# A change to a kernel

A Trainium2 kernel in raw Bass. Each change is traced through the code before it is run; then its result is given, and at the end why.

## The inputs

The reference program's inputs, by name, type and shape:

~~~text
x: float32 [4, 512, 128]
ctx_1024: float32 [4, 32, 128]
mask_BxS2_bk0: bool [4, 32]
mask_BxSxS2_if1: int32 [4, 512, 32]
g_xattn: float32 [4]
g_ffn: float32 [4]
L0_xattn_Wq: float32 [128, 128]
L0_xattn_bq: float32 [128]
L0_xattn_Wk: float32 [128, 128]
L0_xattn_bk: float32 [128]
L0_xattn_Wv: float32 [128, 128]
L0_xattn_bv: float32 [128]
L0_xattn_Wo: float32 [128, 128]
L0_xattn_bo: float32 [128]
L0_ffn_weight: float32 [128, 128]
L0_ffn_bias: float32 [128]
L0_ffn_delta_w: float32 [128, 4]
L0_ffn_delta_act: float32 [1]
L1_xattn_Wq: float32 [128, 128]
L1_xattn_bq: float32 [128]
L1_xattn_Wk: float32 [128, 128]
L1_xattn_bk: float32 [128]
L1_xattn_Wv: float32 [128, 128]
L1_xattn_bv: float32 [128]
L1_xattn_Wo: float32 [128, 128]
L1_xattn_bo: float32 [128]
L1_ffn_Wr: float32 [128, 8]
L1_ffn_br: float32 [8]
L1_ffn_W1: float32 [8, 128, 512]
L1_ffn_b1: float32 [8, 512]
L1_ffn_g1: float32 [8, 512]
L1_ffn_be1: float32 [8, 512]
L1_ffn_W2: float32 [8, 512, 128]
L1_ffn_b2: float32 [8, 128]
L1_ffn_g2: float32 [8, 128]
L1_ffn_be2: float32 [8, 128]
L2_xattn_ln1_g: float32 [128]
L2_xattn_ln1_b: float32 [128]
L2_xattn_ln2_g: float32 [128]
L2_xattn_ln2_b: float32 [128]
L2_xattn_Wq: float32 [128, 1024]
L2_xattn_Wkv: float32 [128, 2048]
L2_xattn_Wo: float32 [1024, 128]
L2_ffn_w_ln1: float32 [128]
L2_ffn_Wq: float32 [128, 1024]
L2_ffn_Wkva: float32 [128, 48]
L2_ffn_Wkvb: float32 [16, 512]
L2_ffn_Wo: float32 [1024, 128]
L2_ffn_w_ln2: float32 [128]
L2_ffn_Wgate: float32 [128, 8]
L2_ffn_expert_bias: float32 [8]
L2_ffn_Wg: float32 [8, 128, 64]
L2_ffn_Wu: float32 [8, 128, 64]
L2_ffn_Wd: float32 [8, 64, 128]
L2_ffn_sWg: float32 [1, 128, 64]
L2_ffn_sWu: float32 [1, 128, 64]
L2_ffn_sWd: float32 [1, 64, 128]
L3_xattn_rms_scale: float32 [128]
L3_xattn_q_w: float32 [4, 128, 32]
L3_xattn_kv_w: float32 [2, 1, 128, 32]
L3_xattn_out_w: float32 [4, 32, 128]
L3_ffn_gate_w: float32 [64, 128]
L3_ffn_gate_bias: float32 [64]
L3_ffn_eg_w: float32 [64, 64, 128]
L3_ffn_eu_w: float32 [64, 64, 128]
L3_ffn_ed_w: float32 [64, 128, 64]
L3_ffn_sg_w: float32 [128, 128]
L3_ffn_su_w: float32 [128, 128]
L3_ffn_sd_w: float32 [128, 128]
~~~

## The kernel

This version passes the check below. Parts that the changes do not touch are left out, as marked.

~~~python
import concourse.bass as bass
from concourse import mybir
from collections import namedtuple
from contextlib import ExitStack
from itertools import chain
import numpy as np
FP32 = mybir.dt.float32
BF16 = mybir.dt.bfloat16
I32 = mybir.dt.int32
ALU = mybir.AluOpType
ACT = mybir.ActivationFunctionType
AX = mybir.AxisListType
P = 128
B, S, D = 4, 512, 128
T = S // P
K = 32
NK2 = S + K
E8 = 8
F1 = 512
FC = F1 // P
# ... lines 21 to 23 left out
LAT, ROPE, NOPE = 16, 32, 32
# ... lines 25 to 28 left out
LN_EPS = 1e-5
# ... lines 30 to 36 left out
def record(**fields):
    return namedtuple("Record", fields)(**fields)
def flamingo_kernel(nc, a, at, early_at, out):
    with ExitStack() as ctx:
        sem_sets = ([], [])
        def sems(parity, names, behind=None):
            first = behind.end if behind else 0
            for n in range(len(sem_sets[parity]), first + len(names)):
                sem_sets[parity].append(ctx.enter_context(nc.semaphore(f"{'even' if parity == 0 else 'odd'}_{n}")))
            return record(end=first + len(names), **dict(zip(names, sem_sets[parity][first:])))
# ... lines 47 to 50 left out
        def sb(name, shape, dt=FP32):
            return ctx.enter_context(nc.sbuf_tensor(name, shape, dt))
        psum = ctx.enter_context(nc.psum_tensor("psum", [P, 8 * 512], FP32))
        def bank(i, n=1):
            return psum[:, 512 * i:512 * (i + n)]
        def chained(eng, sem, start=0):
            count = [start]
            def link(instruction):
                count[0] += 1
                instruction.then_inc(sem, 1)
                eng.wait_ge(sem, count[0])
            return link
        def part(region, offset, shape):
            n = int(np.prod(shape[1:]))
            v = region[0:shape[0], offset:offset + n]
            if len(shape) == 3:
                v = v.rearrange("p (a b) -> p a b", a=shape[1])
            if len(shape) == 4:
                v = v.rearrange("p (a b c) -> p a b c", a=shape[1], b=shape[2])
            return v
        ed3_lo, ed3_n = at["ed3"][0], CH3 * 4 * D
        weights = sb("weights", [P, a["weights"].shape[1] - ed3_n])
# ... lines 73 to 75 left out
        region_a = sb("region_a", [P, 5 * H2 * HD2 + PAIRS * NK2])
# ... lines 77 to 95 left out
        lg1, lb1, lg2, lb2 = (resident(n, 1) for n in ("lg1", "lb1", "lg2", "lb2"))
# ... lines 97 to 109 left out
        w1 = part(region_a, 0, [P, E8, F1])
        w2 = part(region_a, E8 * F1, [P, E8 * FC, D + 1])
        ones_col = w2[:, 0, D:D + 1]
        eg3 = part(region_a, 0, [P, CH3, 512])
        eu3 = part(region_a, CH3 * 512, [P, CH3, 512])
        ed3 = part(region_c, 0, [P, CH3 * 4, D])
        gate = sb("gate", [P, 2, 4])
# ... lines 117 to 136 left out
        xs = [sb(f"x{n}", [P, T, D]) for n in range(3)]
# ... lines 138 to 143 left out
        kvcs = sb("kvcs", [P, 2, K])
        work = sb("work", [P, T * D])
        acc = part(work, 0, [P, T, D])
# ... lines 147 to 157 left out
        mv = sb("mv", [P, T, 2])
        rstd = sb("rstd", [P, T])
        rtmp = sb("rtmp", [P, T])
        rstd2 = sb("rstd2", [P, T])
        xn = sb("xn", [P, T, D])
        xnt = sb("xnt", [P, S])
# ... lines 164 to 168 left out
        turned_f = part(region_a, 0, [P, 4, T, S])
        krot = part(region_a, 4 * T * S, [P, S])
        ktt = part(region_a, 5 * H2 * HD2, [P, PAIRS, NK2])
        kvt = sb("kvt", [P, NK2 + K])
        vtok = part(region_a, 0, [P, 5, H2 * HD2])
        aot = part(region_c, 0, [P, PAIRS, S])
        rows2 = sb("rows2", [P, 3 * 2 * NK2])
        prob2 = part(rows2, 0, [P, 3, 2 * NK2])
        turned = sb("turned", [P, 2 * 2 * T * 256])
# ... lines 178 to 200 left out
        rinv = sb("rinv", [P, T * H2])
        latv = sb("latv", [P, T, 2 * LAT])
        y1 = sb("y1", [P, T, D])
# ... lines 204 to 208 left out
        comb = sb("comb", [P, T, E3])
# ... lines 210 to 223 left out
        spread3 = [pt[:, 0, :], pt[:, 1, :], part(ysb_flat, 0, [P, S]), part(ysb_flat, S, [P, S])]
        gate_t = pt[0:E8, 0, :]
        set_m = record(stats=stats, mv=mv, rstd=rstd, rtmp=rtmp, rstd2=rstd2, xn=xn, xnt=xnt, m8=m8, lg=lg, lge=lge, comb=comb,
                       gsum=gsum)
        set_f = record(stats=sb("stats_f", [P, T, 6]), mv=sb("mv_f", [P, T, 2]), rstd=sb("rstd_f", [P, T]),
                       rtmp=sb("rtmp_f", [P, T]), rstd2=sb("rstd2_f", [P, T]), xn=xn_f, xnt=xnt_f, m8=sb("m8_f", [P, T, 8]),
                       lg=sb("lg_f", [P, T, 8]), lge=sb("lge_f", [P, T, 8]), comb=sb("comb_f", [P, T, 8]),
                       gsum=sb("gsum_f", [P, T]))
# ... lines 232 to 257 left out
        w2_centred = nc.dram_tensor("w2_centred", (P, E8 * FC, D + 1), FP32, kind="Internal").ap()
# ... lines 259 to 268 left out
        SETUP = ("front_in", "moe1_in", "w2_in", "early_in", "rest_in", "zeroed", "cleared", "small", "exp2", "wk3", "dve", "act",
# ... lines 270 to 275 left out
            sp.dma_start(weights[:, lo:hi], a["weights"][:, lo:hi]).then_inc(sem, 16)
# ... lines 277 to 440 left out
        NORM = ("stat", "mv", "rstd", "xn", "xt", "xnt")
        LOADS = ("load0", "load1", "load2", "load3")
        def norm_stats(dve, s, src, w, n=0):
            for t in range(T):
                nc.vector.bn_stats(w.stats[:, t, :], src[:, t, :]).then_inc(s.stat, 1)
            for t in range(T):
                dve.wait_ge(s.stat, T * n + t + 1)
                nc.vector.bn_aggr(w.mv[:, t, :], w.stats[:, t, :]).then_inc(s.mv, 1)
        def norm_rstd(pool, s, w, second_eps=None, n=0, start=None):
# ... lines 450 to 458 left out
        def norm_apply(dve, s, steps, w, scale, dst, sem, src):
            dve.wait_ge(s.rstd, steps)
            for t in range(T):
                nc.vector.tensor_scalar(dst[:, t, :], src[:, t, :], w.mv[:, t, 0:1], scale[:, t:t + 1],
                                        ALU.subtract, ALU.mult).then_inc(sem, 1)
        def keep_turning(products, into):
            for _ in range(products):
                nc.tensor.matmul(into, wq2[:, 0:P], wq2[:, 0:512], start=True, stop=True)
        def transpose_tokens(pe, s, src, dst):
            for t in range(T):
# ... lines 469 to 474 stand in the diff
            for t in range(T):
# ... lines 476 to 479 left out
        def top2_finish(dve, link, s, w):
# ... lines 481 to 485 left out
            nc.vector.tensor_tensor(c8, c8, over(w.gsum[:, :], 2, [P, T, 8]), ALU.mult).then_inc(s.comb, 1)
        def gate_parts(dve, link, s, gates, parts, resid):
            link(nc.vector.tensor_copy(parts[0], gates))
# ... lines 489 to 504 stand in the diff
                    if first_loads:
                        first_loads(sp)
                    clear_set(sp, 1 - k % 2)
# ... lines 508 to 523 stand in the diff
                          "sc1_0", "sc1_1", "sc1_2", "sc1_3", "pt1_0", "pt1_1", "v1_0", "pt1_2", "pt1_3", "v1_1")
        def front(s, b, bk):
# ... lines 526 to 778 left out
            def gpsimd(pool):
# ... lines 780 to 804 left out
                for n in range(T + 2):
# ... lines 806 to 810 left out
                    if n >= 2:
                        t = n - 2
                        pool.wait_ge(s.rsum, t + 1)
                        nc.gpsimd.tensor_tensor(heads(t), heads(t), over(red2[:, H1 * t:H1 * (t + 1)], 2, [P, H1, K]),
# ... lines 815 to 829 stand in the diff
# ... lines 830 to 832 left out
            def y_rows(e, t):
                lo = (D + 1) * (t % 2)
                return y_bank(e, t // 2)[:, lo:lo + D + 1]
            def sums(e):
                rows = psum[:, 512 * (3 + 2 * (e % 2)):512 * (5 + 2 * (e % 2))].rearrange("p (h c) -> p h c", h=2)
# ... lines 838 to 841 left out
# ... lines 842 to 848 stand in the diff
                    link(nc.gpsimd.tensor_scalar(hvar[:, 1, :], hvar[:, 1, :], F1 * LN_EPS, F1 * LN_EPS,
                                                 ALU.add, ALU.max))
                    nc.gpsimd.tensor_tensor(hrs[:, :], hvar[:, 1, :], neg_half[:, :], ALU.pow).then_inc(s.hrstd, 1)
# ... lines 852 to 865 left out
                for i in range(E8 + 2):
# ... lines 867 to 875 left out
                    if i >= 2:
# ... lines 877 to 884 stand in the diff
                    act.wait_ge(s.h, FC * e + f + 1)
                    if e >= 2 and f == 0:
                        act.wait_ge(s.y, e - 1)
                    nc.scalar.activation(chunk(hid, e, f), up_bank(FC * e + f), ACT.Relu,
                                         bias=b1_t[:, f, e:e + 1]).then_inc(s.relu, 1)
# ... lines 890 to 895 left out
                for i in range(E8 + 2):
# ... lines 897 to 916 left out
# ... lines 917 to 924 stand in the diff
# ... lines 925 to 990 left out
                dve.wait_ge(s.acc, T * E8)
# ... lines 992 to 1000 stand in the diff
                mm.then_inc(s.logits, 1)
                def turn_gates():
                    pe.wait_ge(s.comb, 1)
# ... lines 1004 to 1057 left out
                keep_turning(12, bank(1))
# ... lines 1059 to 1065 stand in the diff
            steps = units // 2
            last_rows = (xn[:, :, :].rearrange("p t d -> p (t d)"), xnt[:, :])
# ... lines 1068 to 1117 left out
            with nc.Block() as block:
                @block.sync
                def _(sp):
                    clear_set(sp, 1 - k % 2)
# ... lines 1122 to 1128 stand in the diff
                            nc.gpsimd.tensor_tensor(row(u, j), row(u, j), rinv[:, 2 * u + j:2 * u + j + 1].broadcast_to([P, S]),
                                                    ALU.mult).then_inc(s.pn, 1)
# ... lines 1131 to 1133 left out
                    for n in range(steps):
# ... lines 1135 to 1139 left out
                        normalise(2 * n + 1)
                        nc.gpsimd.tensor_tensor(four, four, for_ctx(rinv, n),
# ... lines 1142 to 1150 stand in the diff
                            pe.wait_ge(s.ev_act if kind == "q" else s.ev_dve, n // 2 - 1)
                        nc.tensor.matmul(bank(n % 4), w[:, P * c:P * (c + 1)], kvt[:, 0:S], start=True,
# ... lines 1153 to 1221 left out
                    def add_output(g):
                        pe.wait_ge(s.on, g + 1)
                        if g == 0:
                            pe.wait_ge(s.ex, 2 * (units - 1))
                        for t in range(T):
                            mm = nc.tensor.matmul(bank(0)[:, P * t:P * (t + 1)], aot[:, g, P * t:P * (t + 1)], wo2[:, g, :],
                                                  start=(g == 0 and t == 0), stop=(g == PAIRS - 1), skip_group_check=True)
                        return mm
# ... lines 1230 to 1253 left out
                    for g in range(4, PAIRS):
                        mm = add_output(g)
# ... lines 1256 to 1266 stand in the diff
                                             scale=float(HD2) ** -0.5).then_inc(s.ev_act, 1)
                    def copy_ctx(p, src):
# ... lines 1269 to 1273 left out
                    def exps(u):
                        act.wait_ge(s.mx, u + 1)
                        if u >= 4:
                            act.wait_ge(s.t, 2 * (u - 4) + 2)
                        for j in range(2):
                            nc.scalar.activation(row(u, j), s_bank(u, j), ACT.Exp, bias=nmax[:, 2 * u + j:2 * u + j + 1],
                                                 accum_out=sum_column(u // T, u % T, j)).then_inc(s.ex, 1)
# ... lines 1281 to 1287 left out
                    def copy_heads(p):
                        act.wait_ge(s.oc, p + 1)
                        nc.scalar.activation(aot[:, p, :], bank(7), ACT.Copy).then_inc(s.on, 1)
# ... lines 1291 to 1301 left out
                    for n in range(1, steps + 3):
# ... lines 1303 to 1313 left out
                        if n % 2 == 1 and n // 2 + 1 < PAIRS:
# ... lines 1315 to 1322 stand in the diff
                    dve.wait_ge(s.pq, 2 * PAIRS + 1)
                    for j in range(2):
                        lo = 64 * j
# ... lines 1326 to 1334 left out
                    def row_max(u):
                        dve.wait_ge(s.s, u + 1)
                        link(nc.vector.tensor_reduce(maxima(u // T)[:, both(u), 0], both_scores(u), AX.X, ALU.max, negate=True))
                        nc.vector.tensor_reduce(nmax[:, 2 * u:2 * u + 2], maxima(u // T)[:, both(u), :], AX.X,
                                                ALU.min).then_inc(s.mx, 1)
                    def reciprocals(u):
                        dve.wait_ge(s.ex, 2 * (u + 1))
                        dve.wait_ge(s.cx_exp, u // 2 + 1)
                        link(nc.vector.tensor_reduce(psum_of[:, 2 * u:2 * u + 2], with_sum(u // T)[:, both(u), :], AX.X, ALU.add))
                        nc.vector.reciprocal(rinv[:, 2 * u:2 * u + 2], psum_of[:, 2 * u:2 * u + 2]).then_inc(s.ri, 1)
# ... lines 1345 to 1375 left out
                    dve.wait_ge(s.y, 1)
# ... lines 1377 to 1384 stand in the diff
            LAG = 3
# ... lines 1386 to 1389 left out
                return bank(2 * (u % 2) + j)
# ... lines 1391 to 1410 stand in the diff
                    pool.wait_ge(s.rstd, 2)
                    nc.gpsimd.tensor_scalar(rtmp[:, :], mv[:, :, 1], LN_EPS, None, ALU.add).then_inc(s.rstd, 1)
                    pool.wait_ge(s.rstd, 3)
                    nc.gpsimd.tensor_tensor(rstd[:, :], rtmp[:, :], neg_half[:, :], ALU.pow).then_inc(s.rstd, 1)
                    for n in range(PAIRS + 1):
                        pool.wait_ge(s.sinm, n + 1)
# ... lines 1417 to 1428 stand in the diff
                    transpose_tokens(pe, s, xn, bank(7))
                    pe.wait_ge(s.xnt, 1)
# ... lines 1431 to 1487 left out
                    def add_output(g):
                        pe.wait_ge(s.on, g + 1)
                        if g == 0:
                            pe.wait_ge(s.ex, 2 * (units - 1))
                        for t in range(T):
# ... lines 1493 to 1508 stand in the diff
                    act.wait_ge(s.xt, 1)
                    nc.scalar.activation(xnt[:, :], bank(7), ACT.Copy).then_inc(s.xnt, 1)
# ... lines 1511 to 1513 left out
                    def exps(u):
                        act.wait_ge(s.mx, u + 1)
                        if u >= 4:
                            act.wait_ge(s.ta, u - 3)
                            act.wait_ge(s.tb, u - 3)
                        for j in range(2):
                            nc.scalar.activation(rows_of(u)[:, j, 0:keys(u)], s_bank(u, j)[:, 0:keys(u)], ACT.Exp,
                                                 bias=nmax[:, 2 * u + j:2 * u + j + 1],
                                                 accum_out=psum_of[:, 2 * u + j:2 * u + j + 1]).then_inc(s.ex, 1)
                    def copy_first(u):
                        act.wait_ge(s.ta, u + 1)
                        if u >= 3 * T:
                            act.wait_ge(s.o, (u // T - 3) // 2 + 1)
                        nc.scalar.activation(turned_to(u, 0), bank(4)[:, 0:keys(u)].rearrange("p (k q) -> p k q", q=P),
                                             ACT.Copy).then_inc(s.ca, 1)
# ... lines 1529 to 1546 stand in the diff
                    norm_apply(dve, s, 2, w, w.rstd2, w.xn, s.xn, x)
# ... lines 1548 to 1554 left out
                    def row_max(u):
                        dve.wait_ge(s.s, u + 1)
                        nc.vector.tensor_reduce(nmax[:, 2 * u:2 * u + 2], both_scores(u), AX.X, ALU.max,
                                                negate=True).then_inc(s.mx, 1)
                    def reciprocals(u):
                        dve.wait_ge(s.ex, 2 * (u + 1))
                        nc.vector.reciprocal(rinv[:, 2 * u:2 * u + 2], psum_of[:, 2 * u:2 * u + 2]).then_inc(s.ri, 1)
                    def copy_second(u):
                        dve.wait_ge(s.tb, u + 1)
# ... lines 1564 to 1576 stand in the diff
                                                ALU.subtract, ALU.mult).then_inc(s.y1, 1)
# ... lines 1578 to 1588 left out
        def back(s, b, bk, bk_sum, w):
# ... lines 1590 to 1713 left out
            def vector(dve):
# ... lines 1715 to 1721 left out
                def gated(c):
                    dve.wait_ge(s.taken, made[f"u{c}"])
                    dve.wait_ge(s.made, made[f"sp{c}"])
# ... lines 1725 to 1731 stand in the diff
                for t in range(T):
                    nc.vector.tensor_scalar(w.xn[:, t, :], y1[:, t, :], w.rstd[:, t:t + 1], None, ALU.mult).then_inc(s.xn, 1)
# ... lines 1734 to 1783 left out
                link(nc.vector.reciprocal(rs, mx))
# ... lines 1785 to 1792 stand in the diff
# ... lines 1793 to 1798 left out
                link(nc.gpsimd.tensor_scalar(w.rtmp[:, :], w.rtmp[:, :], LN_EPS, None, ALU.add))
                nc.gpsimd.tensor_tensor(w.rstd[:, :], w.rtmp[:, :], neg_half[:, :], ALU.pow).then_inc(s.rstd, 1)
# ... lines 1801 to 1808 stand in the diff
                if c >= 4:
                    sp.wait_ge(loads[c % 4], 48 * (c // 4))
                lo = ed3_lo + 4 * D * c
                sp.dma_start(eg3[:, c, :], a["eg3"][:, c, :]).then_inc(loads[c % 4], 16)
# ... lines 1813 to 1819 stand in the diff
            sp.wait_ge(s.rows_out, 16)
            for n in range(4 * CH3):
                if n >= 4:
                    sp.wait_ge(s.hc, n - 2)
                for half in range(2):
                    e = 2 * n + half
                    sp.dma_start(spread3[n % 4][64 * half:64 * (half + 1), :],
# ... lines 1827 to 1832 stand in the diff
        def moe_3(s, b):
            x = xs[b % 3]
            w = set_m
            loads = (s.load0, s.load1, s.load2, s.load3)
# ... lines 1837 to 1841 left out
            def gated_at(step):
                return [i for i in range(max(step - 2, 0), min(step + 1, n_items)) if i + gate_lag(i) == step]
# ... lines 1844 to 1852 stand in the diff
                mm.then_inc(s.logits, 1)
# ... lines 1854 to 1877 left out
                for i in range(n_items + 2):
# ... lines 1879 to 1884 left out
                    if i == n_items + 1:
# ... lines 1886 to 1893 stand in the diff
                for i in range(n_items):
# ... lines 1895 to 1900 left out
                    nc.scalar.activation(hsb[:, i % 2, :], bank(i % 2), ACT.Silu).then_inc(s.silu, 1)
# ... lines 1902 to 1909 stand in the diff
# ... lines 1910 to 1952 left out
                nc.vector.scalar_tensor_tensor(out=x[:, :, :], in0=bank(7).rearrange("p (t d) -> p t d", t=T),
# ... lines 1954 to 1960 stand in the diff
        def next_block():
            block_at[0] += 1
            return block_at[0]
        def front_beside_setup(b):
            k = next_block()
            s0 = sems(k % 2, SETUP)
            sf = sems(k % 2, FRONT, s0)
            def sync(sp):
                load_front_weights(sp, s0)
# ... lines 1970 to 2011 stand in the diff
            def sync(sp):
                spread_gates_3(sp, s3)
# ... lines 2014 to 2028 stand in the diff
# ... lines 2029 to 2042 left out
    rows = np.arange(P)
# ... lines 2044 to 2062 left out
    weights, at = packed({
        "ident": np.eye(P, dtype=f32),
        "causal": np.where(rows[:, None] >= rows[None, :], 0.0, -BIG).astype(f32),
        "pick": np.concatenate([np.tile(np.eye(E8, dtype=f32), (3, 1)), np.zeros((P - 3 * E8, E8), f32)]),
        "fold32": np.tile(np.eye(32, dtype=f32), (3, 1)),
        "cos2": np.concatenate([cos2, cos2]).astype(f32), "sin2": np.concatenate([sin2, sin2]).astype(f32),
# ... lines 2069 to 2122 left out
~~~

## The check

Each version is built for the chip and then run in the instruction-level simulator with its race detector on. The run must end, and the outputs must be finite and agree with the reference within bounds. A version can fail by a data race, a semaphore race, a deadlock, NaN or inf, wrong values, a read of memory that it has not written, or a refusal by the build. The simulator fills memory that was never written with NaN and refuses most reads of bytes that still belong to an earlier tile. The race detector takes semaphore waits and drains, with what follows from them, as order. Queue order serves between TensorE's matmuls and transposes, except in the row-tile case below; on another engine it does not order a compute instruction's write after an earlier compute instruction's read, whatever the distance. It also counts as data races, when nothing orders them, two engines on one PSUM bank and 32-partition quadrant, reads included; two matmuls from different row tiles of one tiling mode into one bank and quadrant; and two Pool instructions in which different Q7 cores both read or both write the same 16 partitions, the cores being counted from each operand's start partition. A wait on an engine's compute instruction covers its earlier compute instructions. Most reads of SBUF or PSUM bytes last written under another tensor's name are refused, padding included.

## Change 1, to the kernel above

~~~diff
--- before.py
+++ after.py
@@ -469,6 +469,25 @@
                 pe.wait_ge(s.xn, t + 1)
                 mm = nc.tensor.transpose(dst[:, P * t:P * (t + 1)], src[:, t, :], ident[:, :])
             mm.then_inc(s.xt, 1)
+        AHEAD = ("a_stat", "a_mv", "a_rstd", "a_xn", "a_xt")
+        def norm_ahead(s, x, w, into, copy, stats_at, turn_at, second_eps=None):
+            own = record(stat=s.a_stat, mv=s.a_mv, rstd=s.a_rstd, xn=s.a_xn, xt=s.a_xt)
+            def tensor(pe):
+                yield turn_at
+                transpose_tokens(pe, own, w.xn, into)
+            def scalar(act):
+                yield turn_at
+                act.wait_ge(s.a_xt, 1)
+                copy(into)
+            def vector(dve):
+                yield stats_at
+                norm_stats(dve, own, x, w)
+                yield stats_at + 2
+                norm_apply(dve, own, 2, w, w.rstd if second_eps is None else w.rstd2, w.xn, s.a_xn, x)
+            def gpsimd(pool):
+                yield stats_at + 1
+                norm_rstd(pool, own, w, second_eps)
+            return record(tensor=tensor, vector=vector, scalar=scalar, gpsimd=gpsimd)
         def top2_shift(link, s, w):
             l8, e8, c8 = w.lg[:, :, 0:8], w.lge[:, :, 0:8], w.comb[:, :, 0:8]
             wide = [P, T, 8]
@@ -489,16 +508,16 @@
             link(nc.vector.tensor_tensor(resid, gates, parts[0], ALU.subtract))
             link(nc.vector.tensor_copy(parts[1], resid))
             nc.vector.tensor_tensor(parts[2], resid, parts[1], ALU.subtract).then_inc(s.parts, 1)
-        def interleave(main, side, when):
-            due = next(side, None)
+        def interleave(main, sides):
+            due = [next(side, None) for side in sides]
             for step in main:
-                while due is not None and when(due) <= step:
-                    due = next(side, None)
-            while due is not None:
-                due = next(side, None)
-        def block_of(k, sync, main, side=None, when=None, first_loads=None):
-            def program(eng, of_main, of_side):
-                interleave(of_main(eng), of_side(eng) if of_side else iter(()), when)
+                for n, side in enumerate(sides):
+                    while due[n] is not None and due[n] <= step:
+                        due[n] = next(side, None)
+            for n, side in enumerate(sides):
+                while due[n] is not None:
+                    due[n] = next(side, None)
+        def block_of(k, sync, main, sides, first_loads=None):
             with nc.Block() as block:
                 @block.sync
                 def _(sp):
@@ -508,16 +527,16 @@
                     sync(sp)
                 @block.tensor
                 def _(pe):
-                    program(pe, main.tensor, side and side.tensor)
+                    interleave(main.tensor(pe), [side.tensor(pe) for side in sides])
                 @block.scalar
                 def _(act):
-                    program(act, main.scalar, side and side.scalar)
+                    interleave(main.scalar(act), [side.scalar(act) for side in sides])
                 @block.vector
                 def _(dve):
-                    program(dve, main.vector, side and side.vector)
+                    interleave(main.vector(dve), [side.vector(dve) for side in sides])
                 @block.gpsimd
                 def _(pool):
-                    program(pool, main.gpsimd, side and side.gpsimd)
+                    interleave(main.gpsimd(pool), [side.gpsimd(pool) for side in sides])
         FRONT = ("inputs", "made", "taken", "stat", "mv", "rstd", "xn", "cstat", "cpool", "cdve", "cn", "blk", "kvx",
                  "quant", "xq", "maxed", "shifted", "exp", "p", "rsum", "p1")
         FRONT_PRODUCTS = ("kv", "xt0", "q0", "ctx", "sc0", "vo", "vo1", "pt0", "y0", "vo3", "xt1", "y1", "xt2", "q1",
@@ -815,15 +834,20 @@
                                                 ALU.mult).then_inc(s.p1, 1)
             return record(tensor=tensor, vector=vector, scalar=scalar, gpsimd=gpsimd)
         MOE_1 = (*NORM, "logits", "gshift", "gexp", "comb", "gt", "gts", "h", "relu", "sq", "low", "high", "total", "y", "hv",
-                 "hrstd", "yb", "yrelu", "ystat", "ymv", "yrstd", "yn", "acc", "be", "dve", "pool", *LOADS)
-        def load_experts_1(sp, s):
+                 "hrstd", "yb", "yrelu", "ystat", "ymv", "yrstd", "yn", "acc", "be", "dve", "pool", *LOADS, *AHEAD)
+        def load_up_1(sp, s, e):
+            sp.dma_start(w1[:, e, :], a["w1"][:, e, :]).then_inc((s.load0, s.load1, s.load2, s.load3)[e % 4], 16)
+        def load_down_1(sp, s, e):
+            sp.dma_start(w2[:, FC * e:FC * (e + 1), :],
+                         w2_centred[:, FC * e:FC * (e + 1), :]).then_inc((s.load0, s.load1, s.load2, s.load3)[e % 4], 16)
+        def load_experts_1(sp, s, experts):
             loads = (s.load0, s.load1, s.load2, s.load3)
-            for e in range(E8):
+            for e in experts:
                 if e >= 4:
                     sp.wait_ge(loads[e % 4], 32 * (e // 4))
-                sp.dma_start(w1[:, e, :], a["w1"][:, e, :]).then_inc(loads[e % 4], 16)
-                sp.dma_start(w2[:, FC * e:FC * (e + 1), :], w2_centred[:, FC * e:FC * (e + 1), :]).then_inc(loads[e % 4], 16)
-        def moe_1(s, b, w):
+                load_up_1(sp, s, e)
+                load_down_1(sp, s, e)
+        def moe_1(s, b, w, normed=False):
             x = xs[b % 3]
             loads = (s.load0, s.load1, s.load2, s.load3)
             def up_bank(k):
@@ -842,7 +866,8 @@
             def chunk(tile, e, f):
                 return tile[:, e % 2, S * f:S * (f + 1)]
             def gpsimd(pool):
-                norm_rstd(pool, s, w)
+                if not normed:
+                    norm_rstd(pool, s, w)
                 link = chained(pool, s.pool)
                 def hidden_rstd(e):
                     pool.wait_ge(s.hv, e + 1)
@@ -877,8 +902,9 @@
                         rows_scale(i - 2)
                     yield 4 * i + 3
             def scalar(act):
-                act.wait_ge(s.xt, 1)
-                nc.scalar.activation(w.xnt[:, :], bank(1), ACT.Copy).then_inc(s.xnt, 1)
+                if not normed:
+                    act.wait_ge(s.xt, 1)
+                    nc.scalar.activation(w.xnt[:, :], bank(1), ACT.Copy).then_inc(s.xnt, 1)
                 act.wait_ge(s.gshift, 1)
                 nc.scalar.activation(w.lge[:, :, 0:8], w.lge[:, :, 0:8], ACT.Exp).then_inc(s.gexp, 1)
                 def relu_hidden(e, f):
@@ -917,8 +943,10 @@
                     yield 4 * i + 3
             def vector(dve):
                 link = chained(dve, s.dve)
-                norm_stats(dve, s, x, w)
-                norm_apply(dve, s, 2, w, w.rstd, w.xn, s.xn, x)
+                if not normed:
+                    norm_stats(dve, s, x, w)
+                    norm_apply(dve, s, 2, w, w.rstd, w.xn, s.xn, x)
+                yield -1
                 dve.wait_ge(s.logits, 1)
                 link(nc.vector.tensor_tensor(w.lg[:, :, 0:8], bank(5)[:, 0:T * 8].rearrange("p (t e) -> p t e", e=8),
                                              over(br1[:, :], 1, [P, T, 8]), ALU.add))
@@ -992,9 +1020,10 @@
                 nc.vector.scalar_tensor_tensor(out=x[:, :, :], in0=acc[:, :, :], scalar=gate[:, 1, 1:2],
                                                in1=x[:, :, :], op0=ALU.mult, op1=ALU.add)
             def tensor(pe):
-                keep_turning(5, bank(3))
-                transpose_tokens(pe, s, w.xn, bank(1))
-                pe.wait_ge(s.xnt, 1)
+                if not normed:
+                    keep_turning(5, bank(3))
+                    transpose_tokens(pe, s, w.xn, bank(1))
+                    pe.wait_ge(s.xnt, 1)
                 for t in range(T):
                     mm = nc.tensor.matmul(bank(5)[:, 8 * t:8 * t + 8], w.xnt[:, P * t:P * (t + 1)], wr1[:, :],
                                           start=True, stop=True)
@@ -1059,7 +1088,13 @@
             return record(tensor=tensor, vector=vector, scalar=scalar, gpsimd=gpsimd)
         ATTENTION_2 = (*NORM, "pq", "ev_act", "ev_dve", "cx", "cx_copied", "v", "v_act", "v_dve", "s", "mx", "dve", "shifted",
                        "cx_exp", "ex", "ri", "pn", "pc", "t", "tc", "ca", "cb", "cc", "o", "oc", "on", "zero", "y")
-        def attention_2(k, b):
+        def keys_of(b):
+            def copy(src):
+                for lo in (S, NK2):
+                    nc.scalar.activation(kvt[:, lo:lo + K], kvcs[:, b % 2, :], ACT.Copy)
+                return nc.scalar.activation(kvt[:, 0:S], src, ACT.Identity, bias=lb2[:, 0:1], scale=lg2[:, 0:1])
+            return copy
+        def attention_2(k, b, normed=False):
             s = sems(k % 2, ATTENTION_2)
             x, w = xs[b % 3], set_m
             units = PAIRS * T
@@ -1122,7 +1157,8 @@
                 @block.gpsimd
                 def _(pool):
                     nc.gpsimd.memset(vtok[0:2 * K, 4, :], 0.0).then_inc(s.zero, 1)
-                    norm_rstd(pool, s, w, LN_EPS)
+                    if not normed:
+                        norm_rstd(pool, s, w, LN_EPS)
                     def normalise(u):
                         pool.wait_ge(s.ri, u + 1)
                         for j in range(2):
@@ -1142,9 +1178,10 @@
                                                 ALU.mult).then_inc(s.pc, 1)
                 @block.tensor
                 def _(pe):
-                    keep_turning(5, bank(0))
-                    transpose_tokens(pe, s, xn, bank(7))
-                    pe.wait_ge(s.xnt, 1)
+                    if not normed:
+                        keep_turning(5, bank(0))
+                        transpose_tokens(pe, s, xn, bank(7))
+                        pe.wait_ge(s.xnt, 1)
                     for n, (kind, c) in enumerate(jobs):
                         w = wq2 if kind == "q" else wkv2
                         if n >= 4:
@@ -1256,11 +1293,9 @@
                     mm.then_inc(s.y, 1)
                 @block.scalar
                 def _(act):
-                    for lo in (S, NK2):
-                        nc.scalar.activation(kvt[:, lo:lo + K], kvcs[:, b % 2, :], ACT.Copy)
-                    act.wait_ge(s.xt, 1)
-                    nc.scalar.activation(kvt[:, 0:S], bank(7), ACT.Identity, bias=lb2[:, 0:1],
-                                         scale=lg2[:, 0:1]).then_inc(s.xnt, 1)
+                    if not normed:
+                        act.wait_ge(s.xt, 1)
+                        keys_of(b)(bank(7)).then_inc(s.xnt, 1)
                     for c in range(PAIRS):
                         act.wait_ge(s.pq, 2 * c + 1)
                         nc.scalar.activation(qtt[:, c, :], bank((2 * c) % 4), ACT.Copy,
@@ -1315,8 +1350,9 @@
                             copy_ctx(n // 2 + 1, turn_bank(ctx_place(n - 1)))
                 @block.vector
                 def _(dve):
-                    norm_stats(dve, s, x, w)
-                    norm_apply(dve, s, 2, w, w.rstd2, w.xn, s.xn, x)
+                    if not normed:
+                        norm_stats(dve, s, x, w)
+                        norm_apply(dve, s, 2, w, w.rstd2, w.xn, s.xn, x)
                     for c in range(PAIRS):
                         dve.wait_ge(s.pq, 2 * c + 2)
                         nc.vector.tensor_copy(ktt[:, c, 0:S], bank((2 * c + 1) % 4)).then_inc(s.ev_dve, 1)
@@ -1377,8 +1413,8 @@
                     nc.vector.scalar_tensor_tensor(out=x[:, :, :], in0=bank(0).rearrange("p (t d) -> p t d", t=T),
                                                    scalar=gate[:, 0, 2:3], in1=x[:, :, :], op0=ALU.mult, op1=ALU.add)
         ATTENTION_2F = (*NORM, "pq", "cosm", "sinm", "rot", "lat", "latv", "s", "mx", "ex", "ri", "pn", "pn_last", "ta", "tb", "ca",
-                        "cb", "o", "on", "y", "y1")
-        def attention_2f(k, b):
+                        "cb", "o", "on", "y", "y1", *AHEAD)
+        def attention_2f(k, b, x_next, xnt_next, early_loads):
             s = sems(k % 2, ATTENTION_2F)
             x, w = xs[b % 3], set_m
             units = PAIRS * T
@@ -1391,20 +1427,25 @@
             def both_scores(u):
                 return bank(2 * (u % 2), 2).rearrange("p (j k) -> p j k", j=2)[:, :, 0:keys(u)]
             def rows_of(u):
-                return part(rows2, 2 * S * (u % 4), [P, 2, S]) if u % 4 < 3 else part(turned, 0, [P, 2, S])
+                return part(rows2, 2 * S * (u % 4), [P, 2, S]) if u % 4 < 3 else part(turned, 2 * S, [P, 2, S])
             def turned_head(p, j):
-                if p % 3 < 2:
-                    return turned_f[:, 2 * (p % 3) + j, :, :]
+                slot = (p + 1) % 3
+                if slot < 2:
+                    return turned_f[:, 2 * slot + j, :, :]
                 return part(region_c if j == 0 else turned, T * S, [P, T, S])
             def turned_to(u, j):
                 t = u % T
                 return turned_head(u // T, j)[:, 0:t + 1, P * t:P * (t + 1)]
             def o_bank(g):
                 return bank(6 + g % 2)
+            def copy_next(src):
+                return nc.scalar.activation(xnt_next[:, :], src, ACT.Copy)
+            ahead = norm_ahead(s, x_next, set_f, bank(1), copy_next, 25, units + 2)
             with nc.Block() as block:
                 @block.sync
                 def _(sp):
                     clear_set(sp, 1 - k % 2)
+                    early_loads(sp, s)
                 @block.gpsimd
                 def _(pool):
                     norm_rstd(pool, s, w, LN_EPS)
@@ -1417,12 +1458,17 @@
                         pool.wait_ge(s.cosm, n + 1)
                         dst = krot[:, :] if n == 0 else qtt[:, n - 1, :]
                         nc.gpsimd.tensor_tensor(dst, dst, pt[:, n % 2, :], ALU.add).then_inc(s.rot, 1)
-                    for u in range(units):
+                    def normalise(u):
                         pool.wait_ge(s.ri, u + 1)
                         heads = 1 if u == units - 1 else 2
                         rows = rows_of(u)[:, 0:heads, 0:keys(u)]
                         nc.gpsimd.tensor_tensor(rows, rows, over(rinv[:, 2 * u:2 * u + heads], 2, [P, heads, keys(u)]),
                                                 ALU.mult).then_inc(s.pn, 1)
+                    def loop():
+                        for u in range(units):
+                            normalise(u)
+                            yield u
+                    interleave(loop(), [ahead.gpsimd(pool)])
                 @block.tensor
                 def _(pe):
                     keep_turning(4, bank(0))
@@ -1493,16 +1539,19 @@
                             mm = nc.tensor.matmul(bank(0)[:, P * t:P * (t + 1)], aot[:, g, P * t:P * (t + 1)], mvo[:, g, :],
                                                   start=(g == 0 and t == 0), stop=(g == groups - 1), skip_group_check=True)
                         return mm
-                    for step in range(units + 4):
-                        if step < units:
-                            scores(step)
-                        if step > units:
-                            add_output(step - units - 1)
-                        if LAG <= step < units + LAG:
-                            turn(step - LAG, 0)
-                            turn(step - LAG, 1)
-                        if step >= 11 and step % (2 * T) == 3:
-                            values(step // (2 * T) - 1)
+                    def loop():
+                        for step in range(units + 4):
+                            if step < units:
+                                scores(step)
+                            if step > units:
+                                add_output(step - units - 1)
+                            if LAG <= step < units + LAG:
+                                turn(step - LAG, 0)
+                                turn(step - LAG, 1)
+                            if step >= 11 and step % (2 * T) == 3:
+                                values(step // (2 * T) - 1)
+                            yield step
+                    interleave(loop(), [ahead.tensor(pe)])
                     add_output(groups - 1).then_inc(s.y, 1)
                 @block.scalar
                 def _(act):
@@ -1529,18 +1578,21 @@
                     def copy_heads(g):
                         act.wait_ge(s.o, g + 1)
                         nc.scalar.activation(aot[:, g, :], bank(6 + g % 2), ACT.Copy).then_inc(s.on, 1)
-                    for step in range(units + 4):
-                        if LAG <= step < units + LAG:
-                            copy_first(step - LAG)
-                        if step < units:
-                            exps(step)
-                        if step == units:
-                            u = units - 1
-                            act.wait_ge(s.ri, units)
-                            nc.scalar.activation(rows_of(u)[:, 1, :], rows_of(u)[:, 1, :], ACT.Copy,
-                                                 scale=rinv[:, 2 * u + 1:2 * u + 2]).then_inc(s.pn_last, 1)
-                        if step >= 11 and step % (2 * T) == 3:
-                            copy_heads(step // (2 * T) - 1)
+                    def loop():
+                        for step in range(units + 4):
+                            if LAG <= step < units + LAG:
+                                copy_first(step - LAG)
+                            if step < units:
+                                exps(step)
+                            if step == units:
+                                u = units - 1
+                                act.wait_ge(s.ri, units)
+                                nc.scalar.activation(rows_of(u)[:, 1, :], rows_of(u)[:, 1, :], ACT.Copy,
+                                                     scale=rinv[:, 2 * u + 1:2 * u + 2]).then_inc(s.pn_last, 1)
+                            if step >= 11 and step % (2 * T) == 3:
+                                copy_heads(step // (2 * T) - 1)
+                            yield step
+                    interleave(loop(), [ahead.scalar(act)])
                 @block.vector
                 def _(dve):
                     norm_stats(dve, s, x, w)
@@ -1564,13 +1616,16 @@
                         if u >= 3 * T:
                             dve.wait_ge(s.o, (u // T - 3) // 2 + 1)
                         nc.vector.tensor_copy(turned_to(u, 1), bank(5)[:, 0:keys(u)].rearrange("p (k q) -> p k q", q=P)).then_inc(s.cb, 1)
-                    for step in range(units + LAG + 1):
-                        if LAG + 1 <= step < units + LAG + 1:
-                            copy_second(step - LAG - 1)
-                        if step < units:
-                            row_max(step)
-                        if 1 <= step <= units:
-                            reciprocals(step - 1)
+                    def loop():
+                        for step in range(units + LAG + 1):
+                            if LAG + 1 <= step < units + LAG + 1:
+                                copy_second(step - LAG - 1)
+                            if step < units:
+                                row_max(step)
+                            if 1 <= step <= units:
+                                reciprocals(step - 1)
+                            yield step
+                    interleave(loop(), [ahead.vector(dve)])
                     dve.wait_ge(s.rstd, 4)
                     for t in range(T):
                         nc.vector.tensor_scalar(xn[:, t, :], x[:, t, :], mv[:, t, 0:1], rstd[:, t:t + 1],
@@ -1725,7 +1780,7 @@
                     if c >= 2:
                         dve.wait_ge(s.y, c - 1)
                     nc.vector.tensor_tensor(htb_m[:, c % 2, :], hn_m[:, :], bk, ALU.mult).then_inc(s.taken, 1)
-                yield 0
+                yield -1
                 norm_stats(dve, s, y1, w)
                 yield 2
                 dve.wait_ge(s.rstd, 4)
@@ -1785,8 +1840,8 @@
                 nc.vector.tensor_tensor(sc, sc, over(rs, 2, [P, g, K]), ALU.mult).then_inc(s.p, 1)
                 yield 32
                 dve.wait_ge(s.made, made["y3"])
-                nc.vector.scalar_tensor_tensor(out=x[:, :, :], in0=bk.rearrange("p (t d) -> p t d", t=T),
-                                               scalar=gate[:, 0, 3:4], in1=x[:, :, :], op0=ALU.mult, op1=ALU.add)
+                link(nc.vector.scalar_tensor_tensor(out=x[:, :, :], in0=bk.rearrange("p (t d) -> p t d", t=T),
+                                                    scalar=gate[:, 0, 3:4], in1=x[:, :, :], op0=ALU.mult, op1=ALU.add))
             def gpsimd(pool):
                 yield 0
                 nc.gpsimd.memset(gate3_m[:, :, 0, :, :], 0.0).then_inc(s.zeroed, 1)
@@ -1801,8 +1856,8 @@
                 yield 23
                 norm_rstd(pool, s, w, 1e-6, n=1, start=4)
             return record(tensor=tensor, vector=vector, scalar=scalar, gpsimd=gpsimd)
-        MOE_3 = (*NORM, "logits", "sig", "comb", "gt", "rows", "rows_out", "spread0", "spread1", "spread2", "spread3", "g", "silu",
-                 "hu", "hc", "y", "dve", "x", *LOADS)
+        MOE_3 = ("logits", "sig", "comb", "gt", "rows", "rows_out", "spread0", "spread1", "spread2", "spread3", "g", "silu",
+                 "hu", "hc", "y", "dve", "x", *LOADS, *AHEAD)
         def load_experts_3(sp, s, chunks):
             loads = (s.load0, s.load1, s.load2, s.load3)
             for c in chunks:
@@ -1813,7 +1868,7 @@
                 sp.dma_start(eu3[:, c, :], a["eu3"][:, c, :]).then_inc(loads[c % 4], 16)
                 sp.dma_start(ed3[:, 4 * c:4 * (c + 1), :].rearrange("p c d -> p (c d)"),
                              a["weights"][:, lo:lo + 4 * D]).then_inc(loads[c % 4], 16)
-        def spread_gates_3(sp, s):
+        def spread_gates_3(sp, s, s_next=None):
             landed = (s.spread0, s.spread1, s.spread2, s.spread3)
             sp.wait_ge(s.rows, 1)
             sp.dma_start(gates3[:, :], gate_rows3).then_inc(s.rows_out, 16)
@@ -1827,6 +1882,9 @@
                                  gates3[e:e + 1, :].broadcast_to([64, S])).then_inc(landed[n % 4], 16)
                 if n % 4 == 1 and n // 4 < 4:
                     load_experts_3(sp, s, (4 + n // 4,))
+                if s_next and n in (18, 21, 24, 27):
+                    sp.wait_ge(s.y, 17)
+                    load_experts_3(sp, s_next, ((n - 18) // 3,))
         def store(sp, s, b):
             sp.wait_ge(s.x, 1)
             sp.dma_start(out[b:b + 1].rearrange("o (t p) d -> p (o t) d", p=P), xs[b % 3][:, :, :]).then_inc(stored, 16)
@@ -1844,9 +1902,6 @@
             def down_at(step):
                 return [i for i in range(max(step - 4, 0), min(step - 1, n_items)) if i + gate_lag(i) + 2 == step]
             def tensor(pe):
-                keep_turning(5, bank(0))
-                transpose_tokens(pe, s, w.xn, bank(7))
-                pe.wait_ge(s.xnt, 1)
                 for t in range(T):
                     mm = nc.tensor.matmul(bank(4)[:, E3 * t:E3 * t + E3], w.xnt[:, P * t:P * (t + 1)], gw3[:, :],
                                           start=True, stop=True)
@@ -1886,8 +1941,6 @@
                         keep_turning(2, bank(0))
                     yield i
             def scalar(act):
-                act.wait_ge(s.xt, 1)
-                nc.scalar.activation(w.xnt[:, :], bank(7), ACT.Copy).then_inc(s.xnt, 1)
                 act.wait_ge(s.logits, 1)
                 nc.scalar.activation(w.lge[:, :, :], bank(4)[:, 0:T * E3].rearrange("p (t e) -> p t e", e=E3),
                                      ACT.Sigmoid).then_inc(s.sig, 1)
@@ -1902,8 +1955,7 @@
                     yield i
             def vector(dve):
                 link = chained(dve, s.dve)
-                norm_stats(dve, s, x, w)
-                norm_apply(dve, s, 2, w, w.rstd, w.xn, s.xn, x)
+                yield -1
                 dve.wait_ge(s.sig, 1)
                 link(nc.vector.tensor_tensor(lg[:, :, :], lge[:, :, :], over(gb3[:, :], 1, [P, T, E3]), ALU.add))
                 link(nc.vector.tensor_reduce(gmask[:, :, :], lg[:, :, :].rearrange("p t (g k) -> p t g k", k=GRP),
@@ -1954,7 +2006,6 @@
                                                scalar=gate[:, 1, 3:4], in1=x[:, :, :], op0=ALU.mult,
                                                op1=ALU.add).then_inc(s.x, 1)
             def gpsimd(pool):
-                norm_rstd(pool, s, w)
                 yield 0
             return record(tensor=tensor, vector=vector, scalar=scalar, gpsimd=gpsimd)
         block_at = [0]
@@ -1970,42 +2021,68 @@
                 load_inputs(sp, sf, b)
                 load_other_weights(sp, s0)
                 keep_centred(sp, s0)
-            block_of(k, sync, front(sf, b, bank(0)), setup(s0), lambda hop: hop)
+            block_of(k, sync, front(sf, b, bank(0)), [setup(s0)])
         def moe_1_beside_front(b, b_front):
             k = next_block()
             s1 = sems(k % 2, MOE_1)
             sf = sems(k % 2, FRONT, s1)
             def sync(sp):
                 load_inputs(sp, sf, b_front)
-                load_experts_1(sp, s1)
-            block_of(k, sync, moe_1(s1, b, set_m), front(sf, b_front, bank(0)), lambda hop: hop)
+                load_experts_1(sp, s1, range(E8))
+            block_of(k, sync, moe_1(s1, b, set_m), [front(sf, b_front, bank(0))])
+        def copy_xnt(src):
+            return nc.scalar.activation(xnt[:, :], src, ACT.Copy)
+        def attention_2f_then_moe_1(b):
+            k = next_block()
+            s_next = sems(1 - k % 2, MOE_1)
+            def early_loads(sp, s):
+                sp.wait_ge(s.o, 3)
+                for e in range(4):
+                    load_up_1(sp, s_next, e)
+                sp.wait_ge(s.o, 4)
+                for e in range(4):
+                    load_down_1(sp, s_next, e)
+            attention_2f(k, b, xs[(b + 1) % 3], set_f.xnt, early_loads)
+        def attention_2f_then_moe_3(b, b_next):
+            k = next_block()
+            s_next = sems(1 - k % 2, MOE_3)
+            def early_loads(sp, s):
+                sp.wait_ge(s.y, 1)
+                load_experts_3(sp, s_next, range(4))
+            attention_2f(k, b, xs[b_next % 3], xnt, early_loads)
         def moe_1_beside_back(b, b_back):
             k = next_block()
             s1 = sems(k % 2, MOE_1)
             s2 = sems(k % 2, BACK, s1)
-            block_of(k, lambda sp: load_experts_1(sp, s1), moe_1(s1, b, set_f), back(s2, b_back, bank(0), bank(7), set_m),
-                     lambda hop: hop)
+            sides = [back(s2, b_back, bank(0), bank(7), set_m)]
+            to_moe_3 = b + 1 < B
+            if to_moe_3:
+                sides.append(norm_ahead(s1, xs[b_back % 3], set_m, bank(7), copy_xnt, 33, 35))
+            def sync(sp):
+                load_experts_1(sp, s1, range(4, E8))
+                if to_moe_3:
+                    sp.wait_ge(s1.y, E8 - 1)
+                    load_experts_3(sp, sems(1 - k % 2, MOE_3), range(4))
+            block_of(k, sync, moe_1(s1, b, set_f, True), sides)
         def moe_3_beside_back(b, b_back):
             k = next_block()
             s3 = sems(k % 2, MOE_3)
             s2 = sems(k % 2, BACK, s3)
             def sync(sp):
-                spread_gates_3(sp, s3)
+                spread_gates_3(sp, s3, sems(1 - k % 2, MOE_3))
                 store(sp, s3, b)
-            block_of(k, sync, moe_3(s3, b), back(s2, b_back, bank(6), bank(5), set_f), lambda hop: hop,
-                     lambda sp: load_experts_3(sp, s3, range(4)))
+            block_of(k, sync, moe_3(s3, b), [back(s2, b_back, bank(6), bank(5), set_f),
+                                             norm_ahead(s3, xs[b_back % 3], set_m, bank(4), copy_xnt, 32, 34)])
         def moe_3_beside_front(b, b_front):
             k = next_block()
             s3 = sems(k % 2, MOE_3)
             sf = sems(k % 2, FRONT, s3)
-            def first_loads(sp):
-                load_experts_3(sp, s3, (0,))
-                load_inputs(sp, sf, b_front)
-                load_experts_3(sp, s3, range(1, 4))
             def sync(sp):
                 spread_gates_3(sp, s3)
                 store(sp, s3, b)
-            block_of(k, sync, moe_3(s3, b), front(sf, b_front, bank(6)), lambda hop: hop, first_loads)
+            block_of(k, sync, moe_3(s3, b), [front(sf, b_front, bank(6)),
+                                             norm_ahead(s3, xs[(b + 1) % 3], set_m, bank(4), keys_of(b + 1), 24, 33, LN_EPS)],
+                     lambda sp: load_inputs(sp, sf, b_front))
         def moe_3_alone(b):
             k = next_block()
             s3 = sems(k % 2, MOE_3)
@@ -2014,15 +2091,16 @@
                 store(sp, s3, b)
                 if b == B - 1:
                     sp.wait_ge(stored, 16 * B)
-            block_of(k, sync, moe_3(s3, b), None, None, lambda sp: load_experts_3(sp, s3, range(4)))
+            block_of(k, sync, moe_3(s3, b), [])
         front_beside_setup(0)
         moe_1_beside_front(0, 1)
         for b in range(B):
-            attention_2(next_block(), b)
-            attention_2f(next_block(), b)
+            attention_2(next_block(), b, 1 <= b < B - 1)
             if b + 1 < B:
+                attention_2f_then_moe_1(b)
                 moe_1_beside_back(b + 1, b)
             else:
+                attention_2f_then_moe_3(b, b - 1)
                 moe_3_beside_back(b - 1, b)
                 moe_3_alone(b)
             if b + 2 < B:
~~~

### Trace

1. Hunks in order.
 - `norm_ahead` and `AHEAD` add five semaphores and norm work in four side streams.
 - `interleave` takes a list of sides; `block_of` follows it.
 - `MOE_1` gains `AHEAD`; its loads split into `load_up_1` (`w1`) and `load_down_1` (`w2`).
 - `moe_1` and `attention_2` skip their norm when `normed`; `keys_of` writes `kvt`.
 - `attention_2f` moves one row slot inside `turned`, rotates the `turned_f` slots, and adds early loads, yielding loops and a norm through `bank(1)`.
 - `back` links its last update of `x`; its first vector yield becomes -1.
 - `moe_3` loses its norm; its first loads move into earlier blocks.
 - The drivers load the first chunks of `eg3`, `eu3`, `ed3` under the previous block and place `norm_ahead` on banks 7 and 4.

2. Do increments on the next block's semaphores meet its clear? In `attention_2f`, `clear_set(sp, 1 - k % 2)` precedes `early_loads(sp, s)` on the same queue. In `block_of`, `clear_set` precedes `sync(sp)`. The next block clears the other parity. `sems(1 - k % 2, MOE_3)` starts at 0, as does the later `sems(k % 2, MOE_3)`, so the names agree. `first_loads` runs before the clear, but now increments only the current `sf`. Closed.

3. Schedule for B = 4. `normed` holds for b = 1, 2. Norms come from `moe_3_beside_front(0, ..)` on `xs[1]` and from b = 1 on `xs[2]`. For b = 3, `to_moe_3` is false and `attention_2(…, 3, False)` norms itself. `moe_3` on b = 2 gets `xnt` from `attention_2f_then_moe_3(3, 2)`. Each consumer has a producer.

4. `attention_2f` slots. `turned` has 2·2·4·256 = 4096 columns. The fourth row slot now holds 1024..2047, and the head half starts at 2048, so they do not overlap. With `slot = (p + 1) % 3`, slot 0 (region_a 0..4095) serves p = 2, 5; slot 1 (4096..8191) serves p = 0, 3, 6; slot 2 serves 1, 4, 7. `sp.wait_ge(s.o, 3)` follows the products of pairs 0 to 5, so w1 experts 0..3 (0..2047) enter a free slot. `s.o` = 4 follows pairs 6 and 7; w2 experts 0..3 fill 4096..4096+16·129 = 6160, below `krot` at 8192. These waits fit the new rotation.

5. `bank(1)` at `turn_at` = 34. Unit 30 scores used banks 0 and 1. `add_output(0)` at step 33 waits `s.ex` ≥ 62, which covers `exps(30)`, and that followed `row_max(30)` through `mx`. The transpose comes later on PE, so the bank has no reader left.

6. Wait cycle in `attention_2f`? DVE runs stats after step 25, pool `norm_rstd` after `normalise(26)`, DVE apply after step 27. `normalise(26)` needs `ri` = 27, made in DVE step 27's body before its yield. It proceeds. The exact alias of `xn_f` is left out.

7. Is `xnt` overwritten while `moe_3` still reads it? PE steps end at 34. Turn 34 therefore comes after all item matmuls, and `copy_xnt` waits on `a_xt`, which covers the earlier PE reads. In the front variant, the copy writes `kvt`.

8. The pool side of `moe_3` yields only 0, so the front's pool stream is drained entirely before `norm_ahead`'s `norm_rstd`, while DVE blocks at step 26 on `s.a_rstd`. Would a front pool instruction need a DVE hop after 26? The hop numbers are left out, so this stays undecided. For `back`, the last pool yield printed is 23, well before 34.

9. `back`'s final update is now `link(...)`, so DVE waits for its completion before `norm_stats` at 33. With sides taken in list order, hop 32 precedes 33. The read after write of `x` is covered.

10. Expert-3 loads under `moe_1_beside_back`: `sp.wait_ge(s1.y, E8 - 1)` then `load_experts_3(..., range(4))`. Since relu of expert e waits `s.y` ≥ e - 1 before reusing the `hid` slot of e - 2, `y` counts one per expert. Value 7 means the products of experts 0..6 are done, while expert 7 is open. `eg3` chunks 0..3 write region_a 0..2047, which is w1 of experts 0..3. `eu3` chunks 0..3 write 4096..6143, inside w2 of experts 0..3. Expert 7's own weights are at w1 3584..4095 and w2 4096+28·129 = 7708..8223, untouched. The weights proper are safe.

11. Does anything else live in w2 of expert 0? `ones_col = w2[:, 0, D:D + 1]` is column 4096 + 128 = 4224. `eu3[:, 0, :]` spans 4096..4607 and covers it. The column of ones is not per-expert data: the `sq`, `low`, `high`, `total` semaphores suggest a matmul against it summing each expert's squared hidden values, and `hv`, `hrstd` for expert 7 then depend on it.

12. Is expert 7's read of `ones_col` before `y` = 7? The printed relu gate for e = 7 is `s.y` ≥ 6, so expert 7's squares need not precede expert 6's output product. `MOE_1` lists `total` beside `y` for one expert; if both belong to one pipeline stage, `total` of expert 7 follows `y` of expert 6 on PE. The PE lines 1004 to 1057 are left out, so the order is inferred. No printed line makes the DMA wait for `total` = 8 or `y` = 8. The old loads came in the next block, behind the block boundary, so this overlap is new. The Trainium skill's DMA page puts ordering in completion semaphores only, and a wait on `y` covers no later PE work.

13. `moe_3_beside_back`: `s.y` ≥ 17 then next chunks 0..3 while items continue. Four items per chunk, after item 0, make items 1..16 the first four chunks; 17 covers them, and the current chunks 4..7 lie elsewhere.

14. Ranking. The DMA of `eu3` chunk 0 over `ones_col`, against expert 7's sum, is the strongest fault. It would appear in the first `moe_1_beside_back`, before any `moe_3` block whose pool order might block. It needs the unseen PE order to put `total` of expert 7 after `y` of expert 6, which the pipeline suggests. The forecast is a data race in SBUF.

Verdict before the run: it fails with a data race (chance of passing: 35 in 100).

### Result

The version failed with a data race.

~~~text
RaceCondition: Single-core race (core 0)
READ(region_a) without proper synchronization with prior op WRITE(region_a) that updates even_17 to 32, but this READ only waited on even_17 >= 0 since its last clear or decrement (9 increments before that are not counted). The prior op is SDMA packets on HWDGE queue of SP (qSPDynamicHW) engines 0,1,2,3,4,5,6,7,8,9,10,11,12,13,14,15 (#62 on engine 0).
Prior Instruction I-5510 :  SP DMACopy out=[dt.float32@region_a_set+4096:[[9472, 128], [1, 512]]] in=[dt.float32@in_eu3_set:[[4096, 128], [1, 512]]] queue=qSPDynamicHW mode=Copy oob_is_err=True cce_op=AluOpType.bypass single_packet=False ant_dge_precooked=True  update:S[even_17]+=16
Current Instruction I-5890 :  PE Matmult wait:S[odd_17]>=8 out=[dt.float32@psum_set+2818:[[4096, 128], [1, 1]]] in=[dt.float32@region_a_set+4224:[[9472, 128], [1, 1]], dt.float32@region_c_set+2048:[[4096, 128], [1, 128]]] start_tensor_calc=True stop_tensor_calc=True tile_size=(128, 128) tile_position=(0, 0) 
~~~

## Trying a fix

Steps 10 to 12 found this. `even_17` is the next block's `load0`, raised by the `eu3` chunk 0 copy at `region_a+4096`; `odd_17` is `total`, whose 8 belongs to expert 7's sum, reading `ones_col` at `region_a+4224`. The added wait must cover that sum; `s1.hv` at `E8` likely does.

~~~diff
--- before.py
+++ after.py
@@ -2063,4 +2063,5 @@
                 if to_moe_3:
                     sp.wait_ge(s1.y, E8 - 1)
+                    sp.wait_ge(s1.hv, E8)
                     load_experts_3(sp, sems(1 - k % 2, MOE_3), range(4))
             block_of(k, sync, moe_1(s1, b, set_f, True), sides)
~~~

`hidden_rstd(e)` waits `hv` at e + 1 before it uses `hvar`, so count 8 should follow expert 7's variance and therefore its reads of `ones_col`. The producing lines are left out, so this is likely, not certain. The queue of SP has no later work in that block, so a wait cycle is unlikely. The pool order of step 8, or another early load that this race hid, remains the main risk. Chance of passing: 70 in 100.

The patched version deadlocked.

~~~text
DeadlockException: Deadlock detected!
simulate(): machine quiescent with 13 timeline(s) still parked — deadlock:
  Core 0: DVE waits for PL, PL waits for DVE.
  Core 0: DVE is stuck at I-7895 (TensorScalarPtr, kernel.py:462): even_23 (Sem168) is 0 and must be >= 2. PL I-8007 (TensorScalarPtr, kernel.py:456) would add 1, but comes 2 instructions after I-8003, where PL is stuck; 77 more instructions would add to it.
  Core 0: PL is stuck at I-8003 (TensorTensor, kernel.py:833): even_45 (Sem190) is 2 and must be >= 3. DVE I-7909 (Reciprocal, kernel.py:788) would add 1, but comes 9 instructions after I-7895, where DVE is stuck; 5 more instructions would add to it.
  Core 0: ACT is stuck at I-7500 (EventSemaphore, just before kernel.py
~~~

### A second try, on top of the first

The race is gone; a deadlock it hid, the doubt of step 8, now shows. By the order of the semaphore names `even_23` is `a_rstd` and `even_45` is the front's `rsum`, so the block is `moe_3_beside_front`. `gpsimd` of `moe_3` yields only 0, so PL drains the front's hops and then `norm_rstd`; at I-8003 it needs `rsum` at 3. DVE, however, entered `norm_apply` at hop 24 + 2 and needs `a_rstd` at 2, while the `Reciprocal` that raises `rsum` follows. The arguments 24 and 33 set it off. A repair must put the norm's waits behind the front on every engine. Yields on PL would depend on unprinted front hops; late hops in the driver do not. The message is cut at ACT.

~~~diff
--- before.py
+++ after.py
@@ -2083,5 +2083,5 @@
                 store(sp, s3, b)
             block_of(k, sync, moe_3(s3, b), [front(sf, b_front, bank(6)),
-                                             norm_ahead(s3, xs[(b + 1) % 3], set_m, bank(4), keys_of(b + 1), 24, 33, LN_EPS)],
+                                             norm_ahead(s3, xs[(b + 1) % 3], set_m, bank(4), keys_of(b + 1), 34, 36, LN_EPS)],
                      lambda sp: load_inputs(sp, sf, b_front))
         def moe_3_alone(b):
~~~

PE steps of `moe_3` end at 34. With hops 34 and 36 each engine should drain the front first, as list order says, and only then wait for the norm, so the cycle of DVE and PL closes. The steps of DVE are left out, but are likely no later. `moe_3_beside_back` is safe by its printed hops. Later blocks have not run yet, and another early load or norm may still fail there. Chance of passing: 66 in 100.

The patched version passed the check.

The check confirms that the first patch ended the reported race and the second the deadlock; the patched version was not run on a chip. That `hv` covers the sum was a guess at left-out lines, and so was it that the steps of DVE in `moe_3` end before 34. Both add more order than the messages ask for: `eg3` and `ed3` wait too, and all of the norm goes behind the front, where, with Pool taking the front first, it is enough that the apply on DVE come after the `rsum` increments that Pool needs. "A repair must put the norm's waits behind the front on every engine" is too strong: PL and DVE need only compatible orders. Of "The arguments 24 and 33" only 24 is in the printed cycle: 33 places the turn on PE and ACT. The drain in `interleave` still goes by list.

## Why change 1 failed

The rule is the message's own: a read on PE and a DMA write of the same bytes need semaphore waits between them. `ones_col` lies in expert 0's slot and is still read for expert 7, so a count of earlier experts' outputs frees their weights but not this column. Before the change the loads came in the following block, behind its boundary.

The second rule: two engines that wait on each other must take their side streams in compatible orders. DVE met the norm's wait in the middle of the front, while Pool, whose main stream yields once, took the whole front first.

A chip can be harmed by the first fault: the Trainium skill's DMA page says that a DMA's semaphore waits are made by the issuing sequencer before dispatch, and SP waited only for `y` at 7, so the matmul could multiply by `eu3` values instead of the `ones_col` data.

The trace in hindsight. The forecast was right. Steps 10 to 12 decided it. Steps 12 and 14 take `total` for the sum's own count. It is what the PE matmul waits for, as `odd_17>=8` shows, so a DMA wait for `total` = 8 would not cover the read. The order that they inferred for the sum itself holds: its read is not among the PE work that the wait on `y` at 7 covers. Steps 11, 12 and 14 rested on left-out PE lines; the message settles that the read exists and is unordered with the load. Step 8 gave the draining order rightly and left open whether a Pool instruction of the front needs a later DVE hop. The first try's run settled that: in `moe_3_beside_front` Pool needed `rsum` at 3, and the `Reciprocal` that raises it comes after DVE's wait for `a_rstd`.

To carry over. When a load moves ahead into a region another phase still uses, list every view of the overwritten columns, including a shared constant column inside one expert's slot, and check that the waits cover the last use of each, on every engine that uses it. When a side stream is added, check that every engine reaches its waits in an order the others can serve.
